# A change to a kernel

A Trainium2 kernel in raw Bass. Each change is traced through the code before it is run; then its result is given, and at the end why.

## The inputs

From the reference program:

~~~python
kernel_name = 'mk_vit_tower_postln_d4_tok_img768_r4_233254'
~~~

The reference program's inputs, by name, type and shape:

~~~text
x: float32 [32, 3, 84, 84]
L0_tok_offset_w: float32 [512, 3, 16, 16]
L0_tok_offset_b: float32 [512]
L0_tok_dconv_w: float32 [192, 3, 16, 16]
L0_tok_bn_gamma: float32 [192]
L0_tok_bn_beta: float32 [192]
L0_attn_Wq: float32 [192, 192]
L0_attn_Wkv: float32 [192, 192]
L0_attn_Wo_ctx: float32 [192, 192]
L0_attn_bo_ctx: float32 [192]
L0_attn_Wo_lat: float32 [192, 192]
L0_attn_bo_lat: float32 [192]
L0_attn_ln_g: float32 [16]
L0_attn_ln_b: float32 [16]
L0_ffn_Wg: float32 [192, 8]
L0_ffn_W1: float32 [8, 192, 1024]
L0_ffn_W2: float32 [8, 512, 192]
L1_attn_Wq: float32 [768, 192]
L1_attn_bq: float32 [768]
L1_attn_Wk: float32 [192, 192]
L1_attn_bk: float32 [192]
L1_attn_Wv: float32 [192, 192]
L1_attn_bv: float32 [192]
L1_attn_A: float32 [16, 16]
L1_attn_id_bias: float32 [48, 16]
L1_attn_sink_scalars: float32 [48, 1, 1]
L1_attn_v_nulls: float32 [4, 192]
L1_attn_Wo: float32 [4, 192, 192]
L1_attn_bo: float32 [4, 192]
L1_ffn_Wg: float32 [8, 192]
L1_ffn_bg: float32 [8]
L1_ffn_Wqkv: float32 [576, 192]
L1_ffn_bqkv: float32 [576]
L1_ffn_Wproj: float32 [192, 192]
L1_ffn_bproj: float32 [192]
L1_ffn_A: float32 [8, 16, 192]
L1_ffn_ba: float32 [8, 16]
L1_ffn_Bm: float32 [8, 576, 16]
L1_ffn_bb: float32 [8, 576]
L2_attn_qkv_w: float32 [576, 192]
L2_attn_proj_w: float32 [192, 192]
L2_attn_proj_b: float32 [192]
L2_ffn_gate_weight: float32 [16, 192]
L2_ffn_Wg: float32 [16, 768, 192]
L2_ffn_Wu: float32 [16, 768, 192]
L2_ffn_Wd: float32 [16, 192, 768]
L2_ffn_Ws_g: float32 [384, 192]
L2_ffn_Ws_u: float32 [384, 192]
L2_ffn_Ws_d: float32 [192, 384]
L3_attn_Wq: float32 [192, 192]
L3_attn_bq: float32 [192]
L3_attn_Wk: float32 [192, 192]
L3_attn_bk: float32 [192]
L3_attn_Wv: float32 [192, 192]
L3_attn_bv: float32 [192]
L3_attn_Wp: float32 [192, 192]
L3_attn_bp: float32 [192]
L3_ffn_W_qkv: float32 [576, 192]
L3_ffn_b_qkv: float32 [576]
L3_ffn_W_gate: float32 [8, 192]
L3_ffn_b_gate: float32 [8]
L3_ffn_A: float32 [8, 16, 192]
L3_ffn_B_lora: float32 [8, 576, 16]
L3_ffn_W_proj: float32 [192, 192]
L3_ffn_b_proj: float32 [192]
~~~

## The kernel

This version passes the check below. Parts that the changes do not touch are left out, as marked.

~~~python
from contextlib import ExitStack, contextmanager
import numpy as np
import concourse.bass as bass
from concourse import mybir
F32 = mybir.dt.float32
U32 = mybir.dt.uint32
TO_INTEGER = 1.5 * 2 ** 23
ALU = mybir.AluOpType
ACT = mybir.ActivationFunctionType
AX_X = mybir.AxisListType.X
IMAGES, TOKENS, DIM = 32, 25, 192
HEADS, HEAD_DIM = 12, 16
QUAD = 32
IMG_PER_TILE = 4
P = QUAD * IMG_PER_TILE
TILES = IMAGES // IMG_PER_TILE
# ... lines 17 to 22 left out
class Tower:
# ... lines 24 to 37 left out
    def sb(self, name, shape):
        return self.scope.enter_context(self.nc.sbuf_tensor(self.prefix + name, shape, F32))
# ... lines 40 to 62 left out
def setup(tw):
    nc = tw.nc
    zeroed, ready = tw.sem("identity_zeroed"), tw.sem("identity_ready")
    with nc.Block() as block:
        @block.gpsimd
        def _(pool):
# ... lines 69 to 72 left out
            nc.gpsimd.affine_select(out=tw.identity[:], in_=tw.identity[:], compare_op=ALU.not_equal, fill=1.0,
                                    base=0, pattern=[[-1, P]], channel_multiplier=1).then_inc(ready, 1)
# ... lines 75 to 77 left out
        self.tw = tw
        self.counted, self.aggregated, self.logged, self.rooted = (tw.sem(name + x) for x in ("_norm_counted", "_norm_aggregated", "_norm_logged", "_norm_rooted"))
    def count(self, dve, t):
        tw = self.tw
# ... lines 82 to 86 left out
        tw = self.tw
# ... lines 88 to 91 left out
        tw = self.tw
# ... lines 93 to 122 left out
        def sb(nm, shape):
            return ctx.enter_context(nc.sbuf_tensor(name + nm, shape, F32))
# ... lines 125 to 451 left out
def attention(tw, name, kind, w, given=None):
# ... lines 453 to 463 left out
    down_in_psum, mix_ready = tw.sem(name + "_down_in_psum"), tw.sem(name + "_mix_ready")
# ... lines 465 to 473 left out
    with ExitStack() as ctx:
        def sb(nm, shape):
            return ctx.enter_context(nc.sbuf_tensor(name + nm, shape, F32))
# ... lines 477 to 520 left out
        def _(pe):
# ... lines 522 to 530 left out
            def adapter_down(f):
                if f:
                    pe.wait_ge(k_first, f)
                for k in range(HALVES):
                    rows = min(ROWS[k], w["down_rows"][k])
                    mm = nc.tensor.matmul(ps_down, w["down"][0:rows, k, :], pair_tokens(f, k)[0:rows], start=(k == 0), stop=(k == 1))
                mm.then_inc(down_in_psum, 1)
# ... lines 538 to 658 left out
        def _(dve):
# ... lines 660 to 677 left out
            def mix_adapters(f):
                dve.wait_ge(down_in_psum, f + 1)
# ... lines 680 to 890 left out
        def sb(nm, shape):
            return ctx.enter_context(nc.sbuf_tensor(name + nm, shape, F32))
# ... lines 893 to 1331 left out
def offsets(tw, k, w, load_rest):
    nc, ins = tw.nc, tw.ins
    names = "shifted conv_y_in_psum conv_x_in_psum placed_y placed_x reduced cleared strip_cleared spread".split()
# ... lines 1335 to 1449 left out
def sample(tw, k, w):
    nc, ins = tw.nc, tw.ins
    BUFFERS = SAMPLE_BUFFERS
    names = "places hat_y_abs hat_y hat_x_sub hat_x_abs hat_x rows_in_psum multiplied summed rows_free places_free".split()
# ... lines 1454 to 1459 left out
    with tw.scratch():
# ... lines 1461 to 1467 left out
        with nc.psum_tensor("ps_rows", [P, 2, KHALVES, 512], F32) as ps, nc.psum_tensor("ps_places", [P, 2, 2 * 512], F32) as ps_places:
# ... lines 1469 to 1477 left out
            far_names = "places_taken moved places hat_y_abs hat_y hat_x_sub hat_x_abs hat_x_taken hat_x rows_in_psum multiplied summed added".split()
# ... lines 1479 to 1497 left out
            with nc.Block() as block:
# ... lines 1499 to 1631 left out
                def _(dve):
# ... lines 1633 to 1676 left out
                    def far_step(i, q, t, p, wy, wx):
# ... lines 1678 to 1686 left out
                        nc.vector.tensor_tensor(into, into, part[:], ALU.add).then_inc(f["added"], 1)
                    far_steps(dve, far, far_step, absolute_places)
def project_and_norm(tw, k, w, load_late):
    nc = tw.nc
    names = "cleared product_in_psum stats aggregated rooted inverted normed activated turned y_ready".split()
# ... lines 1692 to 1787 left out
def front(tw, m, name, wg, experts, pair=True, fetch=None):
    nc = tw.nc
    s = {k: tw.sem("front_" + k) for k in "normed hT_in_psum hT_ready gated logits_ready".split()}
    with nc.psum_tensor(name + "ps_hT", [HALF, 2, 512], F32) as ps_hT, \
# ... lines 1792 to 1806 left out
        def _(pool):
            if pair:
                nc.gpsimd.iota(m.countdown[:], [[-1, 8]], base=8, channel_multiplier=0, allow_small_or_imprecise_dtypes=True).then_inc(m.const, 1)
# ... lines 1810 to 1840 left out
        sb = tw.sb
# ... lines 1842 to 1862 left out
def pick_two(nc, m, after, scores):
    shape = [P, TILES, 8]
    for k in range(2):
        x = scores if k == 0 else m.rest
        after(nc.vector.tensor_reduce(m.best[:, k], x[:, :, 0:8], AX_X, ALU.max))
        after(nc.vector.tensor_tensor(m.cand[:], x[:, :, 0:8], m.best[:, k].to_broadcast(shape), ALU.is_equal))
        after(nc.vector.tensor_tensor(m.cand[:], m.cand[:], m.countdown[:].unsqueeze(1).to_broadcast(shape), ALU.mult))
        after(nc.vector.tensor_reduce(m.first[:], m.cand[:], AX_X, ALU.max))
        after(nc.vector.tensor_tensor(m.chosen[:, :, k, :], m.cand[:], m.first[:].to_broadcast(shape), ALU.is_equal))
# ... lines 1872 to 1897 left out
def spread_gate(tw, m, name, biased):
# ... lines 1899 to 1901 left out
    with nc.sbuf_tensor(name + "_wide", [P, TILES, 8, RANK], F32) as wide, nc.psum_tensor(name + "_ps_spread", [P, 2, 512], F32) as ps, \
# ... lines 1903 to 1936 left out
def choose_pair(tw, m, name, lists):
# ... lines 1938 to 1941 left out
    with nc.psum_tensor(name + "ps_rows", [P, 2, 512], F32) as ps, nc.Block() as block:
# ... lines 1943 to 1951 left out
        def _(pool):
# ... lines 1953 to 1955 left out
            nc.gpsimd.iota(lists.slot[:], [[0, 1]], base=0, channel_multiplier=1, allow_small_or_imprecise_dtypes=True).then_inc(lists.constants, 1)
# ... lines 1957 to 1983 left out
def experts_by_pair(tw, m, name, lists, weights, capacity):
    nc = tw.nc
    norm_of = TokenNorm(tw, name)
    n_exp, hidden = weights.w_in.shape[0], weights.hidden
    ft = hidden // P
    fb, C, RING, AHEAD, NB = ft // 2, capacity, 3, 4, len(weights.win)
    names = "counted listed x_in_psum xT_ready up_in_psum silu gated down_in_psum down_ready first_added added".split()
    s = {k: tw.sem(name + "_" + k) for k in names}
    gathered = [tw.sem(f"{name}_gathered{e}") for e in range(n_exp)]
    ranks_loaded = [tw.sem(f"{name}_ranks_loaded{b}") for b in range(2)]
    scattered = [tw.sem(f"{name}_scattered{b}") for b in range(RING)]
    y_loaded = [tw.sem(f"{name}_y_loaded{c}") for c in range(4)]
    step = tw.sem(name + "_step")
    with ExitStack() as ctx:
        def sb(nm, shape):
            return ctx.enter_context(nc.sbuf_tensor(name + nm, shape, F32))
# ... lines 2000 to 2003 left out
        count, shift = sb("count", [C, 8, 2]), sb("shift", [C, 8, 2])
        xT = sb("xT", [HALF, 2, HALVES, 2 * C])
        act_gate = sb("act_gate", [P, 2, fb, 2 * C])
        hid = sb("hid", [P, 2, ft, 2 * C])
        down = sb("down", [C, RING, 2, DIM])
        bank_x, bank_g, bank_u, bank_d = pb("bank_x"), pb("bank_g"), pb("bank_u"), pb("bank_d")
        ps_x = bank_x[0:HALF, :, 0:HALVES * 2 * C].rearrange("q b (k c) -> q b k c", k=HALVES)
        ps_g, ps_u = (b[:, :, 0:fb * 2 * C].rearrange("p b (f c) -> p b f c", f=fb) for b in (bank_g, bank_u))
        ps_d = bank_d[0:C, :, 0:2 * DIM].rearrange("c b (k n) -> c b k n", k=2)
# ... lines 2013 to 2015 left out
        def _(sp):
# ... lines 2017 to 2025 left out
            for e in range(n_exp):
                if e + AHEAD < n_exp:
                    load_ranks(e + AHEAD)
                if e >= NB:
                    sp.wait_ge(s["up_in_psum"], 2 * (e - NB) + 2)
                    weights.load_in(sp, e)
                    sp.wait_ge(s["down_in_psum"], e - NB + 1)
                    weights.load_out(sp, e)
            sp.wait_ge(s["x_in_psum"], n_exp)
            for b in range(RING):
                sp.wait_ge(scattered[b], 32 * len(range(b, n_exp, RING)))
# ... lines 2037 to 2041 left out
        def _(pool):
            def gather(e):
                pool.wait_ge(s["listed"], e + 1)
                for k in range(2):
                    nc.gpsimd.indirect_dma_start(x[0:C, e, k, :], None, lists.h_rows, bass.IndirectOffsetOnAxis(lists.index[:, e, k:k + 1], 0),
                                                 bounds_check=TILES * P - 1, oob_is_err=False).then_inc(gathered[e], 16)
            def scatter(e):
                pool.wait_ge(s["down_ready"], e + 1)
                for k, rows in enumerate((lists.first_rows, lists.second_rows)):
                    nc.gpsimd.indirect_dma_start(rows, bass.IndirectOffsetOnAxis(lists.index[:, e, k:k + 1], 0), down[:, e % RING, k, :], None,
                                                 bounds_check=TILES * P - 1, oob_is_err=False).then_inc(scattered[e % RING], 16)
# ... lines 2053 to 2057 left out
            for e in range(n_exp):
                scatter(e)
                if e + AHEAD < n_exp:
                    gather(e + AHEAD)
        @block.tensor
        def _(pe):
            def turn(e):
# ... lines 2065 to 2067 left out
                for h in range(HALVES):
                    for k in range(2):
                        mm = nc.tensor.transpose(ps_x[:, e % 2, h, k * C:(k + 1) * C], x[0:C, e, k, h * HALF:(h + 1) * HALF], tw.identity[0:C, 0:C])
# ... lines 2071 to 2081 left out
            def project_down(e):
                pe.wait_ge(s["gated"], 2 * e + 2)
                if e >= 2:
                    pe.wait_ge(s["down_ready"], e - 1)
                for k in range(2):
                    for f in range(ft):
                        mm = nc.tensor.matmul(ps_d[:, e % 2, k, :], hid[:, e % 2, f, k * C:(k + 1) * C], weights.wout[e % NB][:, f, :], start=(f == 0), stop=(f == ft - 1))
                mm.then_inc(s["down_in_psum"], 1)
            turn(0)
            for e in range(n_exp):
# ... lines 2092 to 2096 left out
                if e + 1 < n_exp:
                    turn(e + 1)
                up(e, 1)
            project_down(n_exp - 1)
        @block.vector
        def _(dve):
# ... lines 2103 to 2108 left out
            def list_rows(e):
                dve.wait_ge(ranks_loaded[e % 2], 32 * (e // 2 + 1))
                for k in range(2):
                    nc.vector.tensor_scalar(ranks[0:C, e % 2, k, :], ranks[0:C, e % 2, k, :], lists.slot[0:C, :], 0.0, ALU.is_le, ALU.add,
# ... lines 2113 to 2120 left out
            for e in range(n_exp):
                for c in range(2):
                    dve.wait_ge(s["silu"], 2 * e + c + 1)
                    if e >= 2:
                        dve.wait_ge(s["down_in_psum"], e - 1)
                    nc.vector.tensor_tensor(hid[:, e % 2, c * fb:(c + 1) * fb, :], act_gate[:, c], ps_u[:, c], ALU.mult).then_inc(s["gated"], 1)
                if e + AHEAD < n_exp:
                    list_rows(e + AHEAD)
            for t in range(TILES):
                dve.wait_ge(y_loaded[t // 2], 32)
                nc.vector.scalar_tensor_tensor(out=tw.y[:, t, :], in0=back[:, t, :], scalar=m.total[:, t, :], in1=m.h[:, t, :], op0=ALU.mult, op1=ALU.add).then_inc(s["first_added"], 1)
                dve.wait_ge(s["first_added"], t + 1)
                nc.vector.scalar_tensor_tensor(out=tw.y[:, t, :], in0=back[:, TILES + t, :], scalar=m.first[:, t, :], in1=tw.y[:, t, :], op0=ALU.mult, op1=ALU.add).then_inc(s["added"], 1)
                dve.wait_ge(s["added"], t + 1)
                norm_of.count(dve, t)
            norm_of.end_count(dve)
        @block.scalar
        def _(act):
            def store_x(e):
                act.wait_ge(s["x_in_psum"], e + 1)
                if e >= 2:
                    act.wait_ge(s["up_in_psum"], 2 * e - 2)
                nc.scalar.copy(xT[:, e % 2], ps_x[:, e % 2]).then_inc(s["xT_ready"], 1)
            def gate(e, c):
                i = 2 * e + c
                act.wait_ge(s["up_in_psum"], i + 1)
                if i >= 2:
                    act.wait_ge(s["gated"], i - 1)
                nc.scalar.activation(act_gate[:, c], ps_g[:, c], ACT.Silu).then_inc(s["silu"], 1)
            def store_down(e):
                act.wait_ge(s["down_in_psum"], e + 1)
                if e >= RING:
                    act.wait_ge(scattered[e % RING], 32 * (e // RING))
                nc.scalar.copy(down[:, e % RING], ps_d[:, e % 2]).then_inc(s["down_ready"], 1)
            store_x(0)
            for e in range(n_exp):
                gate(e, 0)
                if e:
                    store_down(e - 1)
                if e + 1 < n_exp:
                    store_x(e + 1)
                gate(e, 1)
            store_down(n_exp - 1)
            norm_of.root(act)
class ExpertWeights:
    def __init__(self, tw, name, hidden, w_in, w_out):
        self.name, self.hidden, self.w_in, self.w_out = name, hidden, w_in, w_out
        self.win, self.wout, self.loaded = [], [], []
    def grow(self, tw, sem, count):
        for b in range(len(self.win), len(self.win) + count):
            self.win.append(tw.sb(f"{self.name}_win{b}", [HALF, HALVES, 2 * self.hidden]))
            self.wout.append(tw.sb(f"{self.name}_wout{b}", [P, self.hidden // P, DIM]))
            self.loaded.append(sem(f"{self.name}_loaded{b}"))
    def load_in(self, sp, e):
        b = e % len(self.win)
        sp.dma_start(self.win[b][:], self.w_in[e].rearrange("(k q) n -> q k n", q=HALF)).then_inc(self.loaded[b], 16)
    def load(self, sp, experts):
        for e in experts:
            self.load_in(sp, e)
            self.load_out(sp, e)
    def load_out(self, sp, e):
        b = e % len(self.win)
        sp.dma_start(self.wout[b][:], self.w_out[e].rearrange("(f q) n -> q f n", q=P)).then_inc(self.loaded[b], 16)
SECOND = 32
class Choice:
    def __init__(self, tw, name, capacity):
        nc = tw.nc
        rounds = -(-capacity // 8)
        self.slots = 8 * rounds
        scope = tw.scope.enter_context
        self.scores = tw.sb("choice_scores", [P, TILES, SECOND + 16])
        self.top = tw.sb("choice_top", [SECOND + 16, rounds, 8])
        self.place = scope(nc.sbuf_tensor(tw.prefix + "choice_place", [SECOND + 16, rounds, 8], U32))
        self.spot = tw.sb("choice_spot", [SECOND + 16, self.slots])
        self.best, self.other_top, self.other_spot, self.wins = (tw.sb("choice_" + nm, [16, self.slots]) for nm in ("best", "other_top", "other_spot", "wins"))
        self.row, self.shift = tw.sb("choice_row", [16, self.slots]), tw.sb("choice_shift", [16, self.slots])
        self.index = scope(nc.sbuf_tensor(tw.prefix + "choice_index", [self.slots, 16], U32))
        self.weight = tw.sb("choice_weight", [self.slots, 16])
        self.h_rows = nc.dram_tensor(tw.prefix + "h_rows", (TILES * P, DIM), F32, kind="Internal").ap()
        self.y_rows = nc.dram_tensor(tw.prefix + "y_rows", (TILES * P, DIM), F32, kind="Internal").ap()
        self.h_saved = tw.sem("choice_h_saved")
def experts_by_row(tw, name, choice, weights, capacity):
    nc = tw.nc
    norm_of = TokenNorm(tw, name)
    n_exp, hidden = weights.w_in.shape[0], weights.hidden
# ... lines 2206 to 2212 stand in the diff
    with ExitStack() as ctx:
        def sb(nm, shape):
            return ctx.enter_context(nc.sbuf_tensor(name + nm, shape, F32))
        def pb(nm):
            return ctx.enter_context(nc.psum_tensor(name + nm, [P, 2, 512], F32))
        x = sb("x", [C, n_exp, DIM])
        xT = sb("xT", [HALF, 2, HALVES, C])
# ... lines 2220 to 2230 stand in the diff
        def _(sp):
            sp.dma_start(rows, tw.y[:]).then_inc(s["y_saved"], 16)
            for e in range(n_exp):
                if e >= NB:
                    sp.wait_ge(s["up_in_psum"], 2 * (e - NB) + 2)
# ... lines 2236 to 2242 stand in the diff
        def _(pool):
            def gather(e):
                nc.gpsimd.indirect_dma_start(x[:, e, :], None, choice.h_rows, bass.IndirectOffsetOnAxis(choice.index[0:C, e:e + 1], 0),
                                             bounds_check=TILES * P - 1).then_inc(gathered[e], 16)
            def scatter(e):
                pool.wait_ge(s["down_ready"], e + 1)
                if e:
                    pool.wait_ge(s["scattered"], 16 * e)
                nc.gpsimd.indirect_dma_start(choice.y_rows, bass.IndirectOffsetOnAxis(choice.index[0:C, e:e + 1], 0), down[:, e % RING, :], None,
                                             bounds_check=TILES * P - 1, compute_op=ALU.add).then_inc(s["scattered"], 16)
            pool.wait_ge(s["lists_ready"], 1)
# ... lines 2254 to 2261 stand in the diff
        @block.tensor
        def _(pe):
            def turn(e):
                pe.wait_ge(gathered[e], 16)
                if e >= 2:
                    pe.wait_ge(s["xT_ready"], e - 1)
                for k in range(HALVES):
                    mm = nc.tensor.transpose(ps_x[:, e % 2, k, :], x[:, e, k * HALF:(k + 1) * HALF], tw.identity[0:C, 0:C])
                mm.then_inc(s["x_in_psum"], 1)
            def up(e, c):
                i = 2 * e + c
                if i >= 2:
                    pe.wait_ge(s["gated"], i - 1)
                for f in range(fb):
                    for ps, at in ((ps_g, 0), (ps_u, hidden)):
                        o = at + (c * fb + f) * P
                        for k in range(HALVES):
                            mm = nc.tensor.matmul(ps[:, c, f, :], weights.win[e % NB][:, k, o:o + P], xT[:, e % 2, k, :], start=(k == 0), stop=(k == 1))
                mm.then_inc(s["up_in_psum"], 1)
            def project_down(e):
                pe.wait_ge(s["gated"], 2 * e + 2)
                if e >= 2:
                    pe.wait_ge(s["down_ready"], e - 1)
                for f in range(ft):
                    mm = nc.tensor.matmul(ps_d[:, e % 2, :], hid[:, e % 2, f, :], weights.wout[e % NB][:, f, :], start=(f == 0), stop=(f == ft - 1))
# ... lines 2287 to 2293 stand in the diff
                pe.wait_ge(s["xT_ready"], e + 1)
                up(e, 0)
                if e:
                    project_down(e - 1)
                if e + 1 < n_exp:
# ... lines 2299 to 2309 stand in the diff
                    if e >= 2:
                        dve.wait_ge(s["down_in_psum"], e - 1)
# ... lines 2312 to 2317 stand in the diff
        def _(act):
            def store_x(e):
                act.wait_ge(s["x_in_psum"], e + 1)
                if e >= 2:
                    act.wait_ge(s["up_in_psum"], 2 * e - 2)
                nc.scalar.copy(xT[:, e % 2], ps_x[:, e % 2]).then_inc(s["xT_ready"], 1)
            def gate(e, c):
                i = 2 * e + c
                act.wait_ge(s["up_in_psum"], i + 1)
                if i >= 2:
                    act.wait_ge(s["gated"], i - 1)
                nc.scalar.activation(act_gate[:, c], ps_g[:, c], ACT.Silu).then_inc(s["silu"], 1)
            def store_down(e):
                act.wait_ge(s["down_in_psum"], e + 1)
                act.wait_ge(s["lists_ready"], 2)
                if e >= RING:
                    act.wait_ge(s["scattered"], 16 * (e - RING + 1))
                nc.scalar.activation(down[:, e % RING, :], ps_d[:, e % 2, :], ACT.Copy, scale=choice.weight[0:C, e:e + 1]).then_inc(s["down_ready"], 1)
            store_x(0)
            for e in range(n_exp):
                gate(e, 0)
                if e:
                    store_down(e - 1)
                if e + 1 < n_exp:
                    store_x(e + 1)
                gate(e, 1)
            store_down(n_exp - 1)
            norm_of.root(act)
def shared_ffn_and_choice(tw, m, name, win, wout, hidden, capacity, choice, fetch):
    nc = tw.nc
    ft = hidden // P
    names = "cleared up silu gated down added sigmoided turned placed".split()
    s = {k: tw.sem(name + "_" + k) for k in names}
    half_cols = IMAGES // 2 * TOKENS
    with ExitStack() as ctx:
        hid = ctx.enter_context(nc.sbuf_tensor(name + "hid", [P, ft, IMAGES, QUAD], F32))
        act_gate = ctx.enter_context(nc.sbuf_tensor(name + "act_gate", [P, 2, IMAGES // 2, TOKENS], F32))
        ps_g = ctx.enter_context(nc.psum_tensor(name + "ps_g", [P, 2, 512], F32))
        ps_u = ctx.enter_context(nc.psum_tensor(name + "ps_u", [P, 2, 512], F32))
        ps_d = ctx.enter_context(nc.psum_tensor(name + "ps_d", [P, 4, 512], F32))
        block = ctx.enter_context(nc.Block())
        parts = [(f, c) for f in range(ft) for c in range(2)]
        @block.sync
        def _(sp):
            sp.dma_start(choice.h_rows.rearrange("(t p) n -> p t n", p=P), m.h[:]).then_inc(choice.h_saved, 16)
            fetch(sp)
        @block.gpsimd
        def _(pool):
            nc.gpsimd.memset(choice.scores[:], 0.0).then_inc(s["cleared"], 1)
            nc.gpsimd.memset(choice.rows[:], 0.0).then_inc(s["cleared"], 1)
            nc.gpsimd.memset(hid[:], 0.0).then_inc(s["cleared"], 1)
        @block.tensor
        def _(pe):
            for i, (f, c) in enumerate(parts):
                if i >= 2:
                    pe.wait_ge(s["gated"], i - 1)
                for ps, at in ((ps_g, 0), (ps_u, hidden)):
                    for k in range(HALVES):
                        x = m.hT[0:HALF, k, :, :].rearrange("q t (j n) -> q (t j) n", n=QUAD)[:, IMAGES // 2 * c:IMAGES // 2 * (c + 1), 0:TOKENS]
                        mm = nc.tensor.matmul(ps[:, i % 2, 0:half_cols], win[:, k, at + f * P:at + (f + 1) * P], x, start=(k == 0), stop=(k == 1))
                mm.then_inc(s["up"], 1)
                if i == 0:
                    pe.wait_ge(s["sigmoided"], 2)
                    for t in range(TILES):
                        mm = nc.tensor.transpose(ps_d[0:SECOND + 16, t // 4, (t % 4) * P:(t % 4 + 1) * P], choice.scores[:, t, :], tw.identity[:])
                    mm.then_inc(s["turned"], 1)
            pe.wait_ge(s["gated"], len(parts))
            for t in range(TILES):
                for f in range(ft):
                    mm = nc.tensor.matmul(ps_d[:, t // 2, (t % 2) * DIM:(t % 2 + 1) * DIM], hid[:, f, 4 * t:4 * t + 4, :], wout[:, f, :],
                                          start=(f == 0), stop=(f == ft - 1))
                mm.then_inc(s["down"], 1)
        @block.scalar
        def _(act):
            act.wait_ge(s["cleared"], 1)
            for at in (0, SECOND):
                nc.scalar.activation(choice.scores[:, :, at:at + 16], m.logits[:], ACT.Sigmoid).then_inc(s["sigmoided"], 1)
            for i in range(len(parts)):
                act.wait_ge(s["up"], i + 1)
                if i >= 2:
# ... lines 2398 to 2400 left out
        def _(dve):
# ... lines 2402 to 2409 left out
            def rank(some):
                for r in some:
                    x = score if r == 0 else choice.work[:, (r - 1) % 2, :]
                    after(nc.vector.max(choice.top[:, r, :], x))
                    nc.vector.max_index(choice.place[:, r, :], choice.top[:, r, :], x).then_inc(s["placed"], 1)
# ... lines 2415 to 2428 left out
            after(nc.vector.tensor_copy(choice.spot[:], flat(choice.place[:])))
# ... lines 2430 to 2442 left out
            for t in range(TILES):
                dve.wait_ge(s["down"], 2 * (t // 2) + 2)
                nc.vector.tensor_tensor(tw.y[:, t, :], ps_d[:, t // 2, (t % 2) * DIM:(t % 2 + 1) * DIM], m.h[:, t, :], ALU.add).then_inc(s["added"], 1)
            dve.wait_ge(s["added"], TILES)
def build(nc, ins, out):
    with ExitStack() as ctx:
        tw = Tower(nc, ctx, ins)
# ... lines 2450 to 2544 left out
        for i, l, extra in ((4, "L1_ffn", 8), (8, "L3_ffn", 0)):
            gate = halves(l + "_gate"), spread(l + "_bg")
            w = {**attention_weights(l, extra), "down_rows": (HALF + 1, HALF), "down": weight("w_" + l + "_down", ins[l + "_down"], [PADDED_ROWS, HALVES, P]),
# ... lines 2548 to 2595 left out
def layout(x):
# ... lines 2597 to 2718 left out
    for l, g, bg, wqkv, bqkv, wp, bp, down, up in (
# ... lines 2720 to 2725 left out
        o[l + "_down"] = with_bias(x(down).reshape(-1, DIM).T, x("ba").reshape(-1) if first else np.zeros(P, np.float32))
# ... lines 2727 to 2754 left out
~~~

## The check

Each version is built for the chip and then run in the instruction-level simulator with its race detector on. The run must end, and the outputs must be finite and agree with the reference within bounds. A version can fail by a data race, a semaphore race, a deadlock, NaN or inf, wrong values, a read of memory that it has not written, or a refusal by the build. The simulator fills memory that was never written with NaN and refuses most reads of bytes that still belong to an earlier tile.

## Change 1, to the kernel above

~~~diff
--- before.py
+++ after.py
@@ -2206,7 +2206,7 @@
     ft = hidden // P
     fb, C, RING, AHEAD, NB = ft // 2, capacity, 3, 8, len(weights.win)
     names = ("y_saved lists_turned lists_ready x_in_psum xT_ready up_in_psum silu gated "
-             "down_in_psum down_ready scattered").split()
+             "down_in_psum down_ready scattered numbered spread_ready spread_in_psum added").split()
     s = {k: tw.sem(name + "_" + k) for k in names}
     gathered = [tw.sem(f"{name}_gathered{e}") for e in range(n_exp)]
     y_loaded = [tw.sem(f"{name}_y_loaded{c}") for c in range(4)]
@@ -2220,11 +2220,13 @@
         act_gate = sb("act_gate", [P, 2, fb, C])
         hid = sb("hid", [P, 2, ft, C])
         down = sb("down", [C, RING, DIM])
+        numbers, place = sb("numbers", [C, TILES * P]), sb("place", [C, 1])
         bank_x, bank_g, bank_u, bank_d = pb("bank_x"), pb("bank_g"), pb("bank_u"), pb("bank_d")
         ps_x = bank_x[0:HALF, :, 0:HALVES * C].rearrange("q b (k c) -> q b k c", k=HALVES)
         ps_g, ps_u = (b[:, :, 0:fb * C].rearrange("p b (f c) -> p b f c", f=fb) for b in (bank_g, bank_u))
         ps_d = bank_d[0:C, :, 0:DIM]
         ps_lists = bank_d[0:choice.slots, 0, 0:32].rearrange("c (k e) -> c k e", k=2)
+        ps_last = lambda t: (bank_g, bank_u)[t // 4][:, t % 4 // 2, t % 2 * DIM:(t % 2 + 1) * DIM]
         rows = choice.y_rows.rearrange("(t p) n -> p t n", p=P)
         block = ctx.enter_context(nc.Block())
         @block.sync
@@ -2236,7 +2238,7 @@
                     weights.load_in(sp, e)
                     sp.wait_ge(s["down_in_psum"], e - NB + 1)
                     weights.load_out(sp, e)
-            sp.wait_ge(s["scattered"], 16 * n_exp)
+            sp.wait_ge(s["scattered"], 16 * (n_exp - 1))
             for c in range(4):
                 sp.dma_start(tw.y[:, 2 * c:2 * c + 2, :], rows[:, 2 * c:2 * c + 2, :]).then_inc(y_loaded[c], 16)
         @block.gpsimd
@@ -2254,8 +2256,9 @@
             pool.wait_ge(choice.h_saved, 16)
             for e in range(AHEAD):
                 gather(e)
+            nc.gpsimd.iota(numbers[:], [[1, TILES * P]], base=0, channel_multiplier=0, allow_small_or_imprecise_dtypes=True).then_inc(s["numbered"], 1)
             pool.wait_ge(s["y_saved"], 16)
-            for e in range(n_exp):
+            for e in range(n_exp - 1):
                 scatter(e)
                 if e + AHEAD < n_exp:
                     gather(e + AHEAD)
@@ -2287,7 +2290,7 @@
                 mm.then_inc(s["down_in_psum"], 1)
             nc.tensor.transpose(ps_lists[:, 0, :], choice.row[:], tw.identity[0:16, 0:16])
             nc.tensor.transpose(ps_lists[:, 1, :], choice.best[:], tw.identity[0:16, 0:16]).then_inc(s["lists_turned"], 1)
-            pe.wait_ge(s["lists_ready"], 2)
+            pe.wait_ge(s["lists_ready"], 3)
             turn(0)
             for e in range(n_exp):
                 pe.wait_ge(weights.loaded[e % NB], 32 * (e // NB + 1))
@@ -2299,11 +2302,19 @@
                     turn(e + 1)
                 up(e, 1)
             project_down(n_exp - 1)
+            pe.wait_ge(s["spread_ready"], 1)
+            pe.wait_ge(s["down_ready"], n_exp)
+            for t in range(TILES):
+                nc.tensor.matmul(ps_last(t), numbers[:, t * P:(t + 1) * P], down[:, (n_exp - 1) % RING, :], start=True, stop=True).then_inc(s["spread_in_psum"], 1)
         @block.vector
         def _(dve):
             dve.wait_ge(s["lists_turned"], 1)
             nc.vector.tensor_scalar(choice.index[:], ps_lists[:, 0, :], 0.25, None, ALU.add).then_inc(s["lists_ready"], 1)
             nc.vector.tensor_copy(choice.weight[:], ps_lists[:, 1, :]).then_inc(s["lists_ready"], 1)
+            nc.vector.tensor_copy(place[:], ps_lists[0:C, 0, n_exp - 1:n_exp]).then_inc(s["lists_ready"], 1)
+            dve.wait_ge(s["lists_ready"], 3)
+            dve.wait_ge(s["numbered"], 1)
+            nc.vector.tensor_scalar(numbers[:], numbers[:], place[:], None, ALU.is_equal).then_inc(s["spread_ready"], 1)
             for e in range(n_exp):
                 for c in range(2):
                     dve.wait_ge(s["silu"], 2 * e + c + 1)
@@ -2312,6 +2323,9 @@
                     nc.vector.tensor_tensor(hid[:, e % 2, c * fb:(c + 1) * fb, :], act_gate[:, c], ps_u[:, c], ALU.mult).then_inc(s["gated"], 1)
             for t in range(TILES):
                 dve.wait_ge(y_loaded[t // 2], 16)
+                dve.wait_ge(s["spread_in_psum"], t + 1)
+                nc.vector.tensor_tensor(tw.y[:, t, :], tw.y[:, t, :], ps_last(t), ALU.add).then_inc(s["added"], 1)
+                dve.wait_ge(s["added"], t + 1)
                 norm_of.count(dve, t)
             norm_of.end_count(dve)
         @block.scalar
~~~

### Trace

1. Hunks in order.
 - Names: four new semaphores `numbered`, `spread_ready`, `spread_in_psum`, `added`.
 - Buffers: `numbers` [C, 1024] F32 (4096 B a partition), `place` [C, 1], and `ps_last(t)`, a view into `bank_g`/`bank_u`.
 - SP: the final `scattered` wait falls from 16*n_exp to 16*(n_exp-1).
 - Pool: an `iota` into `numbers`; the scatter loop ends at n_exp-2.
 - PE: `lists_ready` wait 2 to 3; after the last `project_down`, two waits and eight matmuls of `numbers` with `down`.
 - DVE head: `place` copy, an in-place `is_equal` on `numbers`.
 - DVE tail: wait `spread_in_psum`, add `ps_last(t)` to `tw.y`, wait `added`.

2. Values used. `choice.row` has 16 columns and the transposes use a 16x16 identity, so n_exp = 16. TILES = 8, P = 128, DIM = 192, RING = 3, AHEAD = 8.

3. Does every remaining gather still happen? Pool gathers 0..7 first. The loop e = 0..14 gathers e+8 while that is below 16: e = 0 gives 8, e = 7 gives 15. The removed trip e = 15 gathered nothing. All sixteen `gathered[e]` reach 16.

4. `scattered` now ends at 15*16 = 240. SP waits for 240, which is reached. `store_down(15)` waits for 16*(15-3+1) = 208, also reached. Each scatter first waits for all the earlier ones, so 240 means every scatter has landed before SP reads `y_rows`. The initial store is covered by `pool.wait_ge(s["y_saved"], 16)` ahead of scatter 0, so the DMA back into `tw.y` comes after it too.

5. `lists_ready` has increments for index, weight and place, all on DVE. Pool waits for 1 and needs index; ACT waits for 2 and needs weight as well. The DVE queue is strict FIFO, so the third increment cannot stand in for an earlier one. PE's `pe.wait_ge(s["lists_ready"], 3)` also keeps `project_down` off `bank_d` until the `place` copy has read `ps_lists[0:C, 0, 15:16]`.

6. Is `place` read stale as a pointer scalar? The Trainium skill, on the Vector engine, says its drain does not make a same-engine read after write safe for a [P,1] scalar. Here `dve.wait_ge(s["lists_ready"], 3)` stands between the copy's completion and the compare. `dve.wait_ge(s["numbered"], 1)` orders Pool's write of `numbers`. The compare reads and writes the same addresses element for element, with no shifted overlap.

7. Operands. iota runs on GpSimd into SBUF, values 0..1023, exact in fp32. `place` is F32 [C,1], legal as a scalar. The matmul has K = C, stationary [C,128], moving [C,192], output [128,192], all F32. The add has one PSUM input and one SBUF input, which is legal. No operand is refused on these lines.

8. Does the one-hot give the scatter's value? For token j = t*128+p, the product sums `down[c]` where place[c] = j. `down` already carries `scale=choice.weight`, so the sum equals the removed accumulate. It needs `choice.row` to be an exact integer: the index path adds 0.25 before its U32 conversion, while `is_equal` has no tolerance. The lines that write `choice.row` are left out, so this stays undecided and no fault is built on it.

9. Which slot of `down`? (16-1) % 3 = 0. Scatter 12 read it last; `store_down(15)` waits for 208 = 13 scatters, so 0..12 have finished. PE waits for `down_ready` 16 before reading it. No later write hits the slot.

10. Reuse of `bank_g` and `bank_u`. ACT's last read of `ps_g` is gate(15,1), before `store_down(15)`, whose increment PE awaits. DVE's last read of `ps_u` gives `gated` 32, awaited in `project_down(15)`. Both pairs of banks are idle when the first new matmul starts.

11. Banks of `ps_last`: t = 0 is `bank_g` bank 0 columns 0..191; t = 1 is the same bank, columns 192..383; t = 2, 3 use `bank_g` bank 1; t = 4, 5 `bank_u` bank 0; t = 6, 7 `bank_u` bank 1. 384 columns fit in 512. Each matmul has `start=True`; the second of a pair clears the bits of the bank but not its data, and the first group is already complete, so the values survive.

12. Does DVE read a bank while PE writes it? PE's loop has no wait between matmuls: t = 0 then t = 1, each with `.then_inc(s["spread_in_psum"], 1)`. DVE at t = 0 waits for `spread_in_psum` >= 1, which the first matmul satisfies. It then reads `bank_g` bank 0, columns 0..191. Matmul t = 1 writes the same bank, same 128 partitions, columns 192..383, and completes only at 2. Nothing DVE awaited covers it.

13. Could `y_loaded[0]` order it? That semaphore comes from SP's load after `scattered` 240, which comes from scatter 14, which waits for `down_ready` 15. PE's new matmuls wait for `down_ready` 16 and `spread_ready` 1. The load's chain contains neither `down_ready` 16 nor any `spread_in_psum` count. The DMA latencies make it likely that PE has finished by then in time, but no semaphore says so.

14. The middle and last pairs repeat it: t = 4 waits for 5 while matmul 5 writes `bank_u` bank 0; t = 6 waits for 7 while matmul 7 writes `bank_u` bank 1. Odd t are covered: t = 1 waits for 2, and the next matmul is in another bank.

15. Are disjoint columns enough? The Trainium skill's PSUM page says TensorE writing and VectorE reading one bank and quadrant at once collide even at disjoint columns, and asks for guards by bank. In `shared_ffn_and_choice`, with the same two-tiles-per-bank layout, DVE waits for `2 * (t // 2) + 2`, both tiles of the bank. The new wait is `t + 1`, so step 12's pair is really unordered.

16. Tail: DVE's add on `tw.y` follows `y_loaded[t // 2]`, and `dve.wait_ge(s["added"], t + 1)` separates it from `norm_of.count`. No cycle: PE's waits rest on `down_ready` and on a DVE compare issued before the expert loop. Space: about 4.1 KB is added per partition; the total cannot be formed.

17. Weighing. Deadlock, stale reads, never-written bytes and counts close. Exactness of `choice.row` is open. The one definite fault is the unordered TensorE write and VectorE read in one PSUM bank, for t = 0/1 first. The forecast is a data race reported as a bank conflict; the doubt is that on the likely timing the two accesses do not overlap.

Verdict before the run: it fails with a data race (chance of passing: 27 in 100).

### Result

The version failed with a data race.

~~~text
PsumBankConflict: PSUM bank conflict (core 0): DVE READ(L2_ffnbank_g) and the earlier PE WRITE(L2_ffnbank_g) both use PSUM bank 2, partitions 0-31, and nothing orders them: the earlier instruction is PE instruction #5717 and engine DVE is only synchronized with PE instructions through #5716.
Prior Instruction I-10145 :  PE Matmult out=[dt.float32@L2_ffnbank_g_set+192:[[1024, 128], [1, 192]]] in=[dt.float32@L2_ffndown_set:[[576, 100], [1, 192]], dt.float32@L2_ffnnumbers_set+128:[[1024, 100], [1, 128]]] start_tensor_calc=True stop_tensor_calc=True tile_size=(128, 128) tile_position=(0, 0)  update:S[stage6_L2_ffn_spread_in_psum]++1
Current Instruction I-10255 : DVE TensorTensor wait:S[stage6_L2_ffn_spread_in_psum]>=1 out=[dt.float32@y_set:[[1536, 128], [1, 192]]] in=[dt.float32@y_set:[[1536, 128], [1, 192]], dt.float32@L2_ffnbank_g_set:[[1024, 128], [1, 192]]] op=AluOpType.add  update:S[stage6_L2_ffn_added]++1
~~~

## Trying a fix

Step 12 found it. PE instruction #5717 is matmul t = 1 into `L2_ffnbank_g` columns 192 on; the DVE add of t = 0 waits for `spread_in_psum` >= 1, hence only through #5716. The wait has to count both matmuls of a bank, for all four banks.

~~~diff
--- before.py
+++ after.py
@@ -2324,5 +2324,5 @@
             for t in range(TILES):
                 dve.wait_ge(y_loaded[t // 2], 16)
-                dve.wait_ge(s["spread_in_psum"], t + 1)
+                dve.wait_ge(s["spread_in_psum"], 2 * (t // 2) + 2)
                 nc.vector.tensor_tensor(tw.y[:, t, :], tw.y[:, t, :], ps_last(t), ALU.add).then_inc(s["added"], 1)
                 dve.wait_ge(s["added"], t + 1)
~~~

The counts become 2, 2, 4, 4, 6, 6, 8, 8, so each read follows both writes of its bank, and later matmuls lie in other banks. Eight increments come, so the largest wait is met, and PE waits for nothing in this tail: no deadlock. The race should close. What remains is step 8's doubt: values were not compared before the stop, and `is_equal` needs `choice.row` to come through the transpose as an exact integer. Chance of passing: 82 in 100.

The patched version passed the check.

The run confirms that waiting for both matmuls of a bank clears the race and that values agree on the test's inputs; the patched version was not run on a chip. The patch cures the fault. It gives up overlapping an even tile's add with the odd tile's matmul in its bank; signalling once per bank on PE, with DVE's waits counted in banks, would also do. "PE waits for nothing in this tail" fits only the matmul loop: `spread_ready` and `down_ready` are awaited before it.

## Why change 1 failed

The deciding rule, from the Trainium skill's PSUM page, is that two engines need ordering per bank and quadrant, whatever the columns. Before the change these lines needed none: DVE's closing loop counted `tw.y` out of SBUF after `y_loaded`, and PE wrote nothing to `bank_g` or `bank_u` after its last `up`.

On a chip, an overlap of these accesses raises `PSUM_COLLISION` and corrupts reads, by that page. Whether they overlap in time here, given the DMA round trip before the read, is not run.

The trace in hindsight. The forecast before the first run was right. Step 12 decided it; step 13 rightly refused the DMA chain as ordering, and step 15 supplied the bank rule. Step 14 leaves out the pair t = 2 and 3, which has the same fault in `bank_g` bank 1.

One false step: step 2, "`choice.row` has 16 columns"; it is `[16, self.slots]`, 16 rows (partitions), which is what the 16x16 identity fits. n_exp = 16 was inferred from that, not printed, yet the finding does not need it.

Step 8 left the exactness of `choice.row` open because its writers are left out. The patched version keeps the same `is_equal` and passed, so for the test's inputs the outputs agree within the check's bounds; that `choice.row` is always an exact integer still rests on lines left out. The space total left open in step 16 is settled for the build likewise.

To carry over. When a change packs two matmul outputs into one PSUM bank and reads them from another engine, check that each read is ordered against every write to the same bank and quadrant, not merely against its own tile's: the read waits for that write, or the write waits for the read. A DMA wait orders the read after a write only if its semaphore chain covers that write, by the write's own increment or by a later one that proves it complete.
